# A change to a kernel

A Trainium2 kernel in Tile for eight cores. Each change is traced through the code before it is run; then its result is given, and at the end why.

## The inputs

From the reference program:

~~~python
kernel_name = 'mk_adj_preln_d2_adj_r2_700eb2'
~~~

The reference program's inputs, by name, type and shape, before any split over the cores:

~~~text
x: bfloat16 [6144, 128]
adj: bfloat16 [6144, 6144]
L0_gnn_u: bfloat16 [6144, 2]
L0_gnn_W1: bfloat16 [128, 128]
L0_gnn_b1: bfloat16 [128]
L0_gnn_W2: bfloat16 [128, 128]
L0_gnn_b2: bfloat16 [128]
L0_gnn_Wg: bfloat16 [256, 128]
L0_gnn_bg: bfloat16 [128]
L0_gnn_Wn: bfloat16 [128, 2]
L0_gnn_bn: bfloat16 [2]
L0_gnn_g_in: bfloat16 [128]
L0_gnn_b_in: bfloat16 [128]
L0_gnn_g_out: bfloat16 [128]
L0_gnn_b_out: bfloat16 [128]
L1_gnn_W: bfloat16 [128, 128]
L1_gnn_b: bfloat16 [128]
L1_gnn_a_s: bfloat16 [128, 1]
L1_gnn_a_r: bfloat16 [128, 1]
~~~

## The kernel

This version passes the check below.

~~~python
import heapq
from concourse import mybir
import concourse.bass as bass
A = mybir.AluOpType
F = mybir.ActivationFunctionType
BF = mybir.dt.bfloat16
F32 = mybir.dt.float32
R8 = ("core_a", "core_b", "hbm")
NT = 6
NJ = 48
HW = 132
NA = 4
def input_shard_spec():
    return {"adj": (R8, None), "x": (R8, None), "L0_gnn_u": (R8, None)}
def row(ap):
    return ap.rearrange("(o d) -> o d", o=1)
def col(ap):
    return ap.rearrange("(d o) -> d o", o=1)
def kernel(tc, ins, outs):
    nc = tc.nc
    V, S, T, G, SP = nc.vector, nc.scalar, nc.tensor, nc.gpsimd, nc.sync
    adj, out = ins["adj"], outs[0]
    groups = [list(range(8))]
    with tc.sbuf_pool(name="const", bufs=1) as cp, tc.sbuf_pool(name="big", bufs=1) as big, \
            tc.sbuf_pool(name="ep", bufs=2) as ep, tc.sbuf_pool(name="l1", bufs=3) as l1:
        def kt(shape, dt, name):
            return cp.tile(shape, dt, name=name)
        AT = big.tile([128, NT, NJ, 128], BF, name="AT")
        NM = big.tile([128, NT, NJ, 128], BF, name="NM")
        zall = big.tile([128, 8 * NT * 128], BF, name="zall")
        zv = zall[:].rearrange("p (r t d) -> p r t d", r=8, t=NT)
        hall = [big.tile([128, 8, NA, HW], BF, name="hallA"), big.tile([128, 8, NT - NA, HW], BF, name="hallB")]
        hmine = kt([128, NT, HW], BF, "hmine")
        zmine = kt([128, NT, 128], BF, "zmine")
        scr = NM[:, 2:4, :, :].rearrange("p a j q -> p (a j q)")
        pos = [0]
        def sc(dims, dt):
            n = 1
            for d in dims:
                n *= d
            w = n * (2 if dt == F32 else 1)
            ap = scr[:, pos[0]:pos[0] + w]
            pos[0] += w
            assert pos[0] <= 2 * NJ * 128
            if dt == F32:
                ap = ap.bitcast(F32)
            if len(dims) == 2:
                ap = ap.rearrange("p (a b) -> p a b", a=dims[0])
            return ap
        xb = sc([NT, 128], BF)
        ub = kt([128, NT, 2], BF, "ub")
        gin = sc([128], BF)
        bin_ = sc([128], BF)
        wnb = sc([128, 2], BF)
        bnr = kt([128, 2], BF, "bnr")
        SP.dma_start(out=xb, in_=ins["x"][:, :].rearrange("(t p) d -> p t d", p=128))
        SP.dma_start(out=ub[:], in_=ins["L0_gnn_u"][:, :].rearrange("(t p) d -> p t d", p=128))
        SP.dma_start(out=wnb, in_=ins["L0_gnn_Wn"][:, :].partition_broadcast(128))
        SP.dma_start(out=gin, in_=ins["L0_gnn_g_in"][:].partition_broadcast(128))
        SP.dma_start(out=bin_, in_=ins["L0_gnn_b_in"][:].partition_broadcast(128))
        SP.dma_start(out=bnr[:], in_=ins["L0_gnn_bn"][:].partition_broadcast(128))
        w1 = sc([128], BF)
        SP.dma_start(out=w1, in_=ins["L0_gnn_W1"][:, :])
        an = [NM[:, 4, :, :], NM[:, 5, :, :]]
        SP.dma_start(out=an[0], in_=adj[0:128, :].rearrange("p (j q) -> p j q", q=128))
        w2 = sc([128], BF)
        wg = sc([2, 128], BF)
        wl = sc([128], BF)
        asr = kt([128, 2], BF, "asr")
        bl1 = kt([128, 1], BF, "bl1")
        brow = kt([1, 4, 128], BF, "brow")
        gout = kt([128, 128], BF, "gout")
        bout = sc([128], BF)
        for k, nm in enumerate(("L0_gnn_b1", "L0_gnn_bg", "L0_gnn_b2", "L1_gnn_b")):
            SP.dma_start(out=brow[:, k, :], in_=row(ins[nm][:]))
        SP.dma_start(out=w2, in_=ins["L0_gnn_W2"][:, :])
        SP.dma_start(out=wg, in_=ins["L0_gnn_Wg"][:, :].rearrange("(k p) d -> p k d", p=128))
        SP.dma_start(out=wl, in_=ins["L1_gnn_W"][:, :])
        SP.dma_start(out=an[1], in_=adj[128:256, :].rearrange("p (j q) -> p j q", q=128))
        SP.dma_start(out=asr[:, 0:1], in_=ins["L1_gnn_a_r"][:, :])
        SP.dma_start(out=asr[:, 1:2], in_=ins["L1_gnn_a_s"][:, :])
        SP.dma_start(out=bl1[:], in_=col(ins["L1_gnn_b"][:]))
        SP.dma_start(out=gout[:], in_=ins["L0_gnn_g_out"][:].partition_broadcast(128))
        SP.dma_start(out=bout, in_=ins["L0_gnn_b_out"][:].partition_broadcast(128))
        ident = kt([128, 128], BF, "ident")
        ones = kt([128, 128], BF, "ones")
        mhalf = kt([128, NT], F32, "mhalf")
        zrow = kt([1, 400], BF, "zrow")
        G.memset(mhalf[:], -0.5)
        G.memset(ident[:], 0.0)
        G.affine_select(out=ident[:], in_=ident[:], compare_op=A.not_equal, fill=1.0, base=0,
                        pattern=[[-1, 128]], channel_multiplier=1)
        G.memset(ones[:], 1.0)
        G.memset(zrow[:], 0.0)
        G.memset(hmine[:, :, 131:132], 0.0)
        pv_ = tc.psum_pool(name="pv", bufs=1)
        pv = pv_.__enter__()
        pe_ = tc.psum_pool(name="pe", bufs=2)
        pe = pe_.__enter__()
        ph_ = tc.psum_pool(name="ph", bufs=1)
        ph = ph_.__enter__()
        pn_ = tc.psum_pool(name="pn", bufs=1)
        pn = pn_.__enter__()
        def rstd(dst, var_ap, n):
            V.tensor_scalar(out=dst, in0=var_ap, scalar1=1e-5, scalar2=None, op0=A.add)
            return G.tensor_tensor(out=dst, in0=dst, in1=mhalf[:, 0:n], op=A.pow)
        def stats(src, n, st, mv, rs):
            for t in range(n):
                V.bn_stats(out=st[:, t, :], in_=src[:, t, :])
            for t in range(n):
                V.bn_aggr(out=mv[:, t, :], in_=st[:, t, :])
            return rstd(rs, mv[:, 0:n, 1], n)
        def warm(n, pw=None):
            pw = pw or pe.tile([128, 384], F32, name="pq")
            for k in range(n):
                T.matmul(pw[:], lhsT=ones[:], rhs=ones[:, None, :].to_broadcast([128, 3, 128]), start=True, stop=True)
            return pw
        pw = warm(32)
        wk = lambda n, shape: kt([128] + shape, F32, n)
        uc = wk("uc", [NT, 2])
        gd = wk("gd", [NT])
        cb = wk("cb", [4])
        st1, mv1, rs1, nm1 = wk("st1", [NT, 6]), wk("mv1", [NT, 2]), wk("rs1", [NT]), wk("nm1", [NT])
        st2, mv2, rs2 = wk("st2", [NT, 6]), wk("mv2", [NT, 2]), wk("rs2", [NT])
        dot, gate = wk("dot", [NT]), wk("gate", [NT])
        gateb = kt([128, NT], BF, "gateb")
        h = sc([NT, 128], F32)
        hb = kt([128, NT, 128], BF, "hb")
        xn = sc([NT, 128], BF)
        wd = sc([128], F32)
        wdg = sc([128], F32)
        junk = sc([128], F32)
        V.tensor_scalar(out=uc[:], in0=ub[:], scalar1=1e-10, scalar2=1.0, op0=A.max, op1=A.min)
        S.activation(out=uc[:], in_=uc[:], func=F.Ln)
        V.tensor_scalar(out=uc[:], in0=uc[:], scalar1=-1.0, scalar2=1e-10, op0=A.mult, op1=A.add)
        S.activation(out=uc[:], in_=uc[:], func=F.Ln)
        hv = [slice(0, 3), slice(3, 6)]
        for s_ in hv:
            stats(xb[:, s_, :], 3, st1[:, s_, :], mv1[:, s_, :], rs1[:, s_])
        V.tensor_tensor(out=wd, in0=wnb[:, :, 1], in1=wnb[:, :, 0], op=A.subtract)
        V.scalar_tensor_tensor(out=wdg, in0=wd, scalar=1.0, in1=gin, op0=A.mult, op1=A.mult, accum_out=cb[:, 0:1])
        V.scalar_tensor_tensor(out=junk, in0=wd, scalar=1.0, in1=bin_, op0=A.mult, op1=A.mult, accum_out=cb[:, 1:2])
        for s_ in hv:
            V.scalar_tensor_tensor(out=nm1[:, s_], in0=mv1[:, s_, 0], scalar=-1.0, in1=rs1[:, s_], op0=A.mult, op1=A.mult)
            for t in range(s_.start, s_.stop):
                S.activation(out=h[:, t, :], in_=xb[:, t, :], func=F.Relu, scale=rs1[:, t:t + 1], bias=nm1[:, t:t + 1])
        V.tensor_tensor(out=gd[:], in0=uc[:, :, 1], in1=uc[:, :, 0], op=A.subtract)
        V.tensor_tensor(out=cb[:, 2:3], in0=bnr[:, 0:1], in1=bnr[:, 1:2], op=A.subtract)
        V.tensor_tensor(out=cb[:, 2:3], in0=cb[:, 2:3], in1=cb[:, 1:2], op=A.subtract)
        V.tensor_scalar(out=gd[:], in0=gd[:], scalar1=cb[:, 2:3], scalar2=None, op0=A.add)
        V.tensor_scalar(out=cb[:, 3:4], in0=cb[:, 0:1], scalar1=-1.0, scalar2=None, op0=A.mult)
        for s_ in hv:
            hold = stats(h[:, s_, :], 3, st2[:, s_, :], mv2[:, s_, :], rs2[:, s_])
            for t in range(s_.start, s_.stop):
                V.scalar_tensor_tensor(out=junk, in0=h[:, t, :], scalar=1.0, in1=wdg, op0=A.mult, op1=A.mult,
                                       accum_out=dot[:, t:t + 1])
            V.scalar_tensor_tensor(out=dot[:, s_], in0=mv2[:, s_, 0], scalar=cb[:, 3:4], in1=dot[:, s_],
                                   op0=A.mult, op1=A.add)
        for s_ in hv:
            V.tensor_tensor(out=dot[:, s_], in0=dot[:, s_], in1=rs2[:, s_], op=A.mult)
            V.tensor_tensor(out=gate[:, s_], in0=dot[:, s_], in1=gd[:, s_], op=A.is_gt)
            for t in range(s_.start, s_.stop):
                V.tensor_scalar(out=xn[:, t, :], in0=h[:, t, :], scalar1=mv2[:, t, 0:1], scalar2=rs2[:, t:t + 1],
                                op0=A.subtract, op1=A.mult)
            V.tensor_tensor(out=xn[:, s_, :], in0=xn[:, s_, :], in1=gin[:, None, :].to_broadcast([128, 3, 128]), op=A.mult)
            V.tensor_tensor(out=xn[:, s_, :], in0=xn[:, s_, :], in1=bin_[:, None, :].to_broadcast([128, 3, 128]), op=A.add)
            for t in range(s_.start, s_.stop):
                V.tensor_scalar(out=zmine[:, t, :], in0=xn[:, t, :], scalar1=gate[:, t:t + 1], scalar2=None, op0=A.mult)
        tc.hold_ready_signals(groups, hold.ins)
        with tc.collective(replica_groups=groups, shared_outs=[zall[:]], sems=1) as cc:
            inc = cc.remote_dma_broadcast_einops(zv, zmine[:], remote_sem=cc.sems[0],
                                                 repeat="R p t d -> S p R t d")
            cc.wait_inc(cc.sems[0], inc, acquire=[zall[:]])
        rhs1 = kt([128, 3, 128], BF, "rhs1")
        rhs2 = kt([128, 3, 128], BF, "rhs2")
        rb = kt([1, 3, 128], BF, "rb")
        wcat = kt([128, 130], BF, "wcat")
        wsb = kt([128, 128], BF, "wsb")
        bcat = kt([1, 130], BF, "bcat")
        sb0 = kt([128, 1], F32, "sb0")
        xnT = kt([128, NT, 128], BF, "xnT")
        gbc = kt([128, NT, 128], BF, "gbc")
        x1 = kt([128, NT, 128], F32, "x1")
        for k, c1, c2 in ((0, 0.5, -0.5), (2, 0.5, 0.5)):
            G.tensor_scalar(out=rhs1[:, k, :], in0=w1, scalar1=c1, scalar2=None, op0=A.mult)
            G.tensor_scalar(out=rhs2[:, k, :], in0=w2, scalar1=c2, scalar2=None, op0=A.mult)
        G.tensor_copy(out=rhs1[:, 1, :], in_=wg[:, 0, :])
        G.tensor_copy(out=rhs2[:, 1, :], in_=wg[:, 1, :])
        G.tensor_tensor(out=x1[:], in0=xb, in1=bout[:, None, :].to_broadcast([128, NT, 128]), op=A.add)
        G.tensor_tensor(out=rb[:, 0, :], in0=brow[:, 0, :], in1=brow[:, 2, :], op=A.subtract)
        G.tensor_scalar(out=rb[:, 0, :], in0=rb[:, 0, :], scalar1=0.5, scalar2=None, op0=A.mult)
        G.tensor_copy(out=rb[:, 1, :], in_=brow[:, 1, :])
        G.tensor_tensor(out=rb[:, 2, :], in0=brow[:, 0, :], in1=brow[:, 2, :], op=A.add)
        G.tensor_scalar(out=rb[:, 2, :], in0=rb[:, 2, :], scalar1=0.5, scalar2=None, op0=A.mult)
        G.memset(wcat[:, 128:129], 0.0)
        G.memset(bcat[:, 128:129], 1.0)
        G.tensor_copy(out=bcat[:, 0:128], in_=brow[:, 3, :])
        S.copy(out=hb[:], in_=h)
        V.tensor_copy(out=gateb[:], in_=gate[:])
        with tc.psum_pool(name="ptr", bufs=2) as ptr:
            def nat(it):
                for b in range(6):
                    pt = ptr.tile([128, 8, 128], BF, name="ptr")
                    for k in range(8):
                        T.transpose(pt[:, k, :], an[it][:, b * 8 + k, :], ident[:])
                    if it == 0 and b < 4 or b % 2:
                        S.copy(out=AT[:, it, b * 8:b * 8 + 8, :], in_=pt[:])
                    else:
                        V.tensor_copy(out=AT[:, it, b * 8:b * 8 + 8, :], in_=pt[:])
            nat(0)
            pt = ptr.tile([128, 8, 128], BF, name="ptr")
            for t in range(NT):
                T.transpose(pt[:, t, :], xn[:, t, :], ident[:])
            T.transpose(pt[:, 6, :], wl, ident[:])
            V.tensor_copy(out=xnT[:], in_=pt[:, 0:NT, :])
            V.tensor_copy(out=wcat[:, 0:128], in_=pt[:, 6, :])
            nat(1)
            for half in range(2):
                pg = pe.tile([128, 384], F32, name="pq")
                for t in range(3):
                    T.matmul(pg[:, t * 128:(t + 1) * 128], lhsT=gateb[:, 3 * half + t:3 * half + t + 1].to_broadcast([128, 128]),
                             rhs=ident[:], start=True, stop=True)
                S.copy(out=gbc[:, 3 * half:3 * half + 3, :], in_=pg[:])
            pa = pe.tile([128, 384], F32, name="pq")
            T.matmul(pa[:, 0:2], lhsT=wl, rhs=asr[:], start=True, stop=True)
            T.matmul(pa[:, 2:3], lhsT=bl1[:].to_broadcast([128, 128]), rhs=asr[:, 1:2], start=True, stop=True)
            T.matmul(pa[0:1, 4:5], lhsT=bl1[:], rhs=asr[:, 0:1], start=True, stop=True)
            S.copy(out=wcat[:, 129:130], in_=pa[:, 0:1])
            S.copy(out=wsb[:], in_=pa[:, 1:2].to_broadcast([128, 128]))
            S.copy(out=sb0[:], in_=pa[:, 2:3])
            S.copy(out=bcat[:, 129:130], in_=pa[0:1, 4:5])
        pacc_ = tc.psum_pool(name="pacc", bufs=1)
        pacc = pacc_.__enter__()
        sbc = kt([128, NT, 128], BF, "sbc")
        s025 = kt([128, NT, 128], BF, "s025")
        stf, mvf, rsf = wk("stf", [NT, 6]), wk("mvf", [NT, 2]), wk("rsf", [NT])
        stg, mvg, rsg = wk("stg", [NT, 6]), wk("mvg", [NT, 2]), wk("rsg", [NT])
        def negmask(it):
            for q in range(6):
                js = slice(8 * q, 8 * q + 8)
                V.tensor_scalar(out=NM[:, it, js, :], in0=AT[:, it, js, :], scalar1=0.0, scalar2=-1.0, op0=A.is_gt, op1=A.add)
                yield 0.55
        vt = pv.tile([128, 4, 128], F32, name="vt")
        pneg = []
        n_det = 3 * NJ
        det = [0]
        def nat5():
            for it in range(2, NT - 1):
                SP.dma_start_transpose(out=AT[:, it, :, :], in_=adj[it * 128:(it + 1) * 128, :])
            SP.dma_start(out=an[1], in_=adj[640:768, :].rearrange("p (j q) -> p j q", q=128))
            yield 22.7
            for b in range(6):
                pt = pn.tile([128, 8, 128], BF, name="pn")
                for k in range(8):
                    T.transpose(pt[:, k, :], an[1][:, b * 8 + k, :], ident[:])
                S.copy(out=AT[:, 5, b * 8:b * 8 + 8, :], in_=pt[:])
                yield 0.9
            pneg.append(pn.tile([128, 8, 128], BF, name="pn")[:, 0:2, :].rearrange("p a b -> p (a b)").bitcast(F32))
        def detect(n):
            for _ in range(n):
                k = det[0]
                det[0] += 1
                T.matmul(pneg[0], lhsT=NM[:, k // NJ, k % NJ, :], rhs=AT[:, k // NJ, k % NJ, :], start=(k == 0),
                         stop=(k == n_det - 1))
        def layer0(t):
            v2 = vt[:, t % 2, :]
            pq = pe.tile([128, 384], F32, name="pq")
            T.matmul(pq[:], lhsT=ones[0:1, :], rhs=rb[:], start=True, stop=False)
            T.matmul(pq[:, 256:384], lhsT=ident[:], rhs=hb[:, t, :], start=False, stop=False)
            T.matmul(pq[:], lhsT=xnT[:, t, :], rhs=rhs1[:], start=False, stop=False)
            for j in range(NJ):
                T.matmul(v2, lhsT=zv[:, j // NT, j % NT, :], rhs=AT[:, t, j, :], start=(j == 0), stop=(j == NJ - 1))
                if j % 8 == 7:
                    yield 0.53
            v2b = ep.tile([128, 128], BF, name="v2b")
            th = ep.tile([128, 128], F32, name="th")
            f = ep.tile([128, 128], F32, name="f")
            y = ep.tile([128, 128], F32, name="y")
            h1 = ep.tile([128, 128], BF, name="h1")
            h1T = ep.tile([128, 128], BF, name="h1T")
            V.tensor_tensor(out=v2b[:], in0=v2, in1=gbc[:, t, :], op=A.mult)
            yield 0.35
            T.matmul(pq[:], lhsT=v2b[:], rhs=rhs2[:], start=False, stop=True)
            yield 0.4
            S.activation(out=th[:], in_=pq[:, 128:256], func=F.Tanh, scale=0.5)
            yield 0.35
            V.tensor_tensor(out=f[:], in0=th[:], in1=pq[:, 0:128], op=A.mult)
            yield 0.33
            V.tensor_tensor(out=f[:], in0=f[:], in1=pq[:, 256:384], op=A.add)
            yield 0.33
            V.bn_stats(out=stf[:, t, :], in_=f[:])
            yield 0.33
            V.bn_aggr(out=mvf[:, t, :], in_=stf[:, t, :])
            yield 0.2
            rstd(rsf[:, t:t + 1], mvf[:, t:t + 1, 1], 1)
            V.scalar_tensor_tensor(out=y[:], in0=f[:], scalar=mvf[:, t, 0:1], in1=gout[:], op0=A.subtract, op1=A.mult)
            yield 0.85
            V.scalar_tensor_tensor(out=x1[:, t, :], in0=y[:], scalar=rsf[:, t:t + 1], in1=x1[:, t, :], op0=A.mult, op1=A.add)
            yield 0.33
            V.bn_stats(out=stg[:, t, :], in_=x1[:, t, :])
            yield 0.33
            V.bn_aggr(out=mvg[:, t, :], in_=stg[:, t, :])
            yield 0.2
            pows.append(rstd(rsg[:, t:t + 1], mvg[:, t:t + 1, 1], 1))
            yield 0.85
            V.tensor_scalar(out=h1[:], in0=x1[:, t, :], scalar1=mvg[:, t, 0:1], scalar2=rsg[:, t:t + 1], op0=A.subtract, op1=A.mult)
            yield 0.4
            p = ph.tile([128, 512], F32, name="ph")
            hT = p[:, 448:512].bitcast(BF)
            T.transpose(hT, h1[:], ident[:])
            yield 0.3
            V.tensor_scalar(out=h1T[:], in0=hT, scalar1=0.0, scalar2=None, op0=A.max)
            yield 0.3
            T.matmul(p[:, 0:130], lhsT=ones[0:1, :], rhs=bcat[:], start=True, stop=False)
            T.matmul(p[:, 0:130], lhsT=h1T[:], rhs=wcat[:], start=False, stop=True)
            T.matmul(p[:, 256:384], lhsT=wsb[:], rhs=h1T[:], start=True, stop=True)
            yield 0.5
            S.copy(out=hmine[:, t, 0:130], in_=p[:, 0:130])
            S.activation(out=sbc[:, t, :], in_=p[:, 256:384], func=F.Identity, bias=sb0[:])
            yield 0.35
            V.tensor_tensor(out=hmine[:, t, 130:131], in0=p[:, 129:130], in1=hmine[:, t, 129:130], op=A.subtract)
            yield 0.25
            V.tensor_scalar(out=s025[:, t, :], in0=sbc[:, t, :], scalar1=0.25, scalar2=None, op0=A.mult)
            done.append(t)
        done = []
        quiet = [0]
        pows = []
        def exchange(dst, src):
            with tc.collective(replica_groups=groups, shared_outs=[dst], sems=1) as cc:
                inc = cc.remote_dma_broadcast_einops(dst, src, remote_sem=cc.sems[0], repeat="R p t d -> S p R t d")
                cc.wait_inc(cc.sems[0], inc, acquire=[dst])
        rneg = [kt([128, 8, NA], F32, "rnegA"), kt([128, 8, NT - NA], F32, "rnegB")]
        rpos = [kt([128, 8, NA], F32, "rposA"), kt([128, 8, NT - NA], F32, "rposB")]
        def rvec(g):
            V.tensor_tensor(out=rpos[g][:], in0=hall[g][:, :, :, 129], in1=hall[g][:, :, :, 130], op=A.add)
            V.tensor_scalar(out=rneg[g][:], in0=rpos[g][:], scalar1=-1.0, scalar2=None, op0=A.mult)
            V.tensor_scalar(out=rpos[g][:], in0=rpos[g][:], scalar1=1.25, scalar2=None, op0=A.mult)
        acc = [pacc.tile([128, 3, 129], F32, name="acc%d" % g) for g in range(2)]
        for g in range(2):
            T.matmul(acc[g][:], lhsT=zrow[:, 0:128], rhs=zrow[:, 0:387], start=True, stop=False, skip_group_check=True)
        class Chunk:
            def __init__(self, n, jts, i0, ni, pc):
                self.jts, self.i0, self.ni, self.w, self.pc, self.nj = jts, i0, ni, ni * 128, pc, len(jts)
                self.m = zall[:, (n % 6) * 1024:(n % 6) * 1024 + 1024]
                self.sl = slice(i0, i0 + ni)
                self.m4 = self.m.rearrange("p (b a q) -> p b a q", a=ni, b=self.nj)
                self.m3 = self.m.rearrange("p (b c) -> p b c", b=self.nj)
            def jcol(self, k):
                g, r, t = self.jts[k]
                return r * NT + NA * g + t
            def scores(self):
                for k, (g, r, t) in enumerate(self.jts):
                    V.tensor_scalar(out=self.m4[:, k], in0=sbc[:, self.sl, :], scalar1=rneg[g][:, r, t:t + 1],
                                    scalar2=rpos[g][:, r, t:t + 1], op0=A.max, op1=A.add)
            def add(self):
                sv = s025[:, self.sl, :].rearrange("p a q -> p (a q)")
                for eng, lo, hi in ((G, 0, self.pc), (V, self.pc, self.w)):
                    eng.tensor_tensor(out=self.m3[:, :, lo:hi], in0=self.m3[:, :, lo:hi],
                                      in1=sv[:, None, lo:hi].to_broadcast([128, self.nj, hi - lo]), op=A.add)
            def mult(self):
                k = 0
                while k < self.nj:
                    e = k + 1
                    while e < self.nj and self.jcol(e) == self.jcol(e - 1) + 1:
                        e += 1
                    j0 = self.jcol(k)
                    V.tensor_tensor(out=self.m4[:, k:e], in0=self.m4[:, k:e],
                                    in1=AT[:, self.sl, j0:j0 + e - k, :].rearrange("p a b q -> p b a q"), op=A.mult)
                    k = e
            def expo(self):
                self.p = l1.tile([128, 1024], BF, name="p", bufs=4)
                S.activation(out=self.p[:], in_=self.m, func=F.Exp, scale=0.8)
            def pe(self, last):
                p4 = self.p[:].rearrange("p (b a q) -> p b a q", a=self.ni, b=self.nj)
                for k, (g, r, t0) in enumerate(self.jts):
                    rhs = hall[g][:, r, t0, 0:129]
                    for a in range(self.ni):
                        t = self.i0 + a
                        T.matmul(acc[t // 3][:, t % 3, :], lhsT=NM[:, t, self.jcol(k), :], rhs=rhs, start=False,
                                 stop=False, skip_group_check=True)
                        T.matmul(acc[t // 3][:, t % 3, :], lhsT=p4[:, k, a, :], rhs=rhs, start=False,
                                 stop=last and k == self.nj - 1, skip_group_check=True)
        om = lambda t: zmine[:, t, :] if t < NA else hmine[:, t, 0:128]
        rd, okd = wk("rd", [NT]), wk("okd", [NT])
        negs = wk("negs", [40])
        bad = wk("bad", [4])
        D_LO, D_HI = 0.04, 1e30
        def finish(ts):
            for t in ts:
                V.reciprocal(out=rd[:, t:t + 1], in_=acc[t // 3][:, t % 3, 128:129])
                V.scalar_tensor_tensor(out=om(t), in0=acc[t // 3][:, t % 3, 0:128], scalar=rd[:, t:t + 1],
                                       in1=x1[:, t, :], op0=A.mult, op1=A.add)
        def check_rows(t0, t1):
            for a, b in ((t0, min(t1, 3)), (max(t0, 3), t1)):
                if a < b:
                    D = acc[a // 3][:, a % 3:a % 3 + b - a, 128]
                    V.tensor_scalar(out=okd[:, a:b], in0=D, scalar1=D_HI, scalar2=None, op0=A.is_le)
                    V.scalar_tensor_tensor(out=okd[:, a:b], in0=D, scalar=D_LO, in1=okd[:, a:b], op0=A.is_ge, op1=A.mult)
        def send(g):
            i0, ni, w, src = ((0, NA, 128, zmine[:, 0:NA, :]), (NA, NT - NA, HW, hmine[:, NA:NT, :]))[g]
            ov = NM[:, g, :, :].rearrange("p a b -> p (a b)")[:, 0:8 * ni * w].rearrange("p (r t d) -> p r t d", r=8, t=ni)
            exchange(ov, src)
            orow = out[:, :].rearrange("(r t p) d -> p r t d", r=8, p=128)
            for t in range(ni):
                SP.dma_start(out=orow[:, :, i0 + t, :], in_=ov[:, :, t, 0:128])
            return ov
        def negscan(k):
            t, j = 3 + k // 12, (k % 12) * 4
            S.activation(out=vt[:], in_=AT[:, t, j:j + 4, :], func=F.Relu, scale=-1.0, accum_out=negs[:, k:k + 1])
        def neg_flag():
            V.scalar_tensor_tensor(out=vt[:, 0, :], in0=pneg[0], scalar=1.0, in1=ident[:], op0=A.mult, op1=A.mult,
                                   accum_out=negs[:, 36:37])
            V.tensor_reduce(out=bad[:, 0:1], in_=negs[:, 0:37], axis=mybir.AxisListType.X, op=A.add)
            V.tensor_scalar(out=bad[:, 0:1], in0=bad[:, 0:1], scalar1=0.0, scalar2=None, op0=A.is_gt)
            V.tensor_scalar(out=bad[:, 0:1], in0=bad[:, 0:1], scalar1=-1.0, scalar2=None, op0=A.mult)
        def row_flag():
            V.tensor_reduce(out=bad[:, 1:2], in_=okd[:], axis=mybir.AxisListType.X, op=A.add)
            V.tensor_scalar(out=hmine[:, NA:NT, 128], in0=bad[:, 1:2].to_broadcast([128, 2]), scalar1=bad[:, 0:1],
                            scalar2=float(NT), op0=A.add, op1=A.not_equal)
        def fallback():
            flat = lambda ap: ap.rearrange("p a j q -> p (a j q)")
            X = flat(NM[:, 2:4]).bitcast(F32).rearrange("p (j q) -> p j q", q=128)
            tmp = flat(NM[:, 4:5]).bitcast(F32)
            U = tmp[:, 0:1024].rearrange("p (j q) -> p j q", q=128)
            M1 = tmp[:, 1024:2048].rearrange("p (j q) -> p j q", q=128)
            rall = tmp[:, 2048:2096]
            mx = tmp[:, 2112:2240]
            mrow = tmp[:, 2240:2241]
            mxb = tmp[:, 2304:2368].bitcast(BF)
            dg = tmp[:, 2368:2432].bitcast(BF)
            pb = NM[:, 5]
            rv = rall.rearrange("p (r t) -> p r t", t=NT)
            for g, sl in ((0, slice(0, NA)), (1, slice(NA, NT))):
                V.tensor_scalar(out=rv[:, :, sl], in0=rneg[g][:], scalar1=-1.0, scalar2=None, op0=A.mult)
            pm, pT = fps[:, 0:128], fps[:, 256:320].bitcast(BF)
            for t in range(NT):
                for q in range(6):
                    js = slice(8 * q, 8 * q + 8)
                    V.tensor_tensor(out=U, in0=sbc[:, t, None, :].to_broadcast([128, 8, 128]),
                                    in1=rall[:, js, None].to_broadcast([128, 8, 128]), op=A.add)
                    V.scalar_tensor_tensor(out=U, in0=U, scalar=0.2, in1=U, op0=A.mult, op1=A.max)
                    V.tensor_tensor(out=U, in0=U, in1=AT[:, t, js, :], op=A.mult)
                    V.tensor_scalar(out=M1, in0=AT[:, t, js, :], scalar1=0.0, scalar2=-1.0, op0=A.is_gt, op1=A.add)
                    V.scalar_tensor_tensor(out=U, in0=M1, scalar=1.0, in1=U, op0=A.add, op1=A.mult)
                    V.scalar_tensor_tensor(out=X[:, js, :], in0=M1, scalar=9e15, in1=U, op0=A.mult, op1=A.add)
                V.tensor_reduce(out=mx, in_=X.rearrange("p j q -> p q j"), axis=mybir.AxisListType.X, op=A.max)
                V.tensor_copy(out=mxb, in_=mx)
                T.transpose(pT, mxb, ident[:])
                V.tensor_reduce(out=mrow, in_=pT, axis=mybir.AxisListType.X, op=A.max)
                V.tensor_scalar(out=dg, in0=ident[:], scalar1=mrow, scalar2=None, op0=A.mult)
                T.matmul(pm, lhsT=ones[:], rhs=dg, start=True, stop=True)
                V.tensor_tensor(out=X, in0=X, in1=pm[:, None, :].to_broadcast([128, NJ, 128]), op=A.subtract)
                S.activation(out=pb, in_=X, func=F.Exp)
                for j in range(NJ):
                    r, tt = j // NT, j % NT
                    rhs = hall[0][:, r, tt, 0:129] if tt < NA else hall[1][:, r, tt - NA, 0:129]
                    T.matmul(acc[t // 3][:, t % 3, :], lhsT=pb[:, j, :], rhs=rhs, start=(j == 0), stop=(j == NJ - 1),
                             skip_group_check=True)
                finish([t])
        specs = [([(0, r, t0), (0, r, t0 + 1)], 0, NA, 352) for r in range(8) for t0 in (0, 2)]
        specs += [([(1, r, 0), (1, r, 1)], 0, NA, 352) for r in range(8)]
        n1 = len(specs)
        specs += [([(0, r, t) for t in range(4)], NA, 2, 216) for r in range(8)]
        specs += [([(1, r + e, t) for e in range(2) for t in range(2)], NA, 2, 216) for r in range(0, 8, 2)]
        n2 = len(specs)
        LAG = 2
        heap = []
        def at(time, gen):
            heapq.heappush(heap, (time, len(heap) + order[0], gen))
            order[0] += 100
        order = [0]
        chunks = []
        def attention():
            for s_ in range(n2 + LAG):
                if s_ < n2:
                    chunks.append(Chunk(s_, *specs[s_]))
                    chunks[s_].scores()
                    yield 0.4
                    chunks[s_].add()
                    yield 0.3
                c_ = s_ - LAG
                if c_ >= 0:
                    chunks[c_].mult()
                    yield 0.3
                    chunks[c_].expo()
                    detect(4 if c_ < 6 else 5 if c_ < 30 else 0)
                    for k in range(6 * (c_ - 6) // 5, 6 * (c_ - 5) // 5):
                        negscan(k) if k >= 0 else None
                    chunks[c_].pe(c_ in (n1 - 1, n2 - 1))
                    yield 0.5
                if c_ == n1 + 1:
                    finish(range(0, NA))
                    check_rows(0, NA)
                if c_ == n1 + 4:
                    send(0)
            neg_flag()
            finish(range(NA, NT))
            check_rows(NA, NT)
            row_flag()
        def slow(gen, skip, factor):
            for k, dt in enumerate(gen):
                yield dt if k < skip else dt * factor
        for t, start, f in ((0, 30.0, 1.0), (1, 33.3, 1.0), (2, 36.7, 1.0), (3, 42.0, 1.0), (4, 47.5, 1.0), (5, 56.0, 1.4)):
            at(start, slow(layer0(t), 6, f))
        for t, start, f in ((0, 31.0, 1.0), (1, 36.5, 1.0), (2, 41.0, 1.0), (3, 46.5, 1.0), (4, 66.0, 4.0), (5, 80.0, 4.0)):
            at(start, slow(negmask(t), 0, f))
        at(30.0, nat5())
        def exch(g):
            while len(done) < (NA, NT)[g]:
                yield 0.1
            exchange(hall[g][:], hmine[:, (0, NA)[g]:(NA, NT)[g], :])
            quiet[0] = (0, 3)[g]
            yield (3.4, 9.0)[g]
            rvec(g)
        at(50.0, exch(0))
        at(56.5, attention())
        at(60.0, exch(1))
        with tc.manual_schedule():
            while heap:
                time, o, gen = heapq.heappop(heap)
                try:
                    dt = next(gen)
                    heapq.heappush(heap, (time + dt, o, gen))
                except StopIteration:
                    pass
            assert det[0] == n_det, det
            ovb = send(1)
            fps = ph.tile([128, 512], F32, name="ph")
            flg = kt([128, 8], BF, "flg")
            flag = kt([1, 1], mybir.dt.int32, "flag")
            V.tensor_copy(out=flg[:], in_=ovb[:, :, 0, 128])
            T.matmul(fps[0:1, 400:408], lhsT=ones[:, 0:1], rhs=flg[:], start=True, stop=True)
            V.tensor_reduce(out=bad[0:1, 2:3], in_=fps[0:1, 400:408], axis=mybir.AxisListType.X, op=A.max)
            V.tensor_scalar(out=flag[:], in0=bad[0:1, 2:3], scalar1=0.0, scalar2=None, op0=A.is_gt)
        redo = nc.values_load(flag[0:1, 0:1], min_val=0, max_val=1)
        with tc.If(redo > 0):
            fallback()
            send(0)
            send(1)
        for c in (pacc_, pn_, ph_, pe_, pv_):
            c.__exit__(None, None, None)
~~~

## The check

Each version is built for the chip and then run in the instruction-level simulator with its race detector on. The run must end, and the outputs must be finite and agree with the reference within bounds. A version can fail by a data race, a semaphore race, a deadlock, NaN or inf, wrong values, a read of memory that it has not written, or a refusal by the build. The simulator fills memory that was never written with NaN and refuses most reads of bytes that still belong to an earlier tile. Tile gives a tile its slot at its first write; tiles of one tag take their slots in the order in which the code first writes them, while other ready work may be reordered; a deadlock over slots is found when the kernel is built.

## Change 1, to the kernel above

~~~diff
--- before.py
+++ after.py
@@ -203,6 +203,8 @@
                     pt = ptr.tile([128, 8, 128], BF, name="ptr")
                     for k in range(8):
                         T.transpose(pt[:, k, :], an[it][:, b * 8 + k, :], ident[:])
+                    if it == 1:
+                        warm(2, pw)
                     if it == 0 and b < 4 or b % 2:
                         S.copy(out=AT[:, it, b * 8:b * 8 + 8, :], in_=pt[:])
                     else:
@@ -237,24 +239,28 @@
         stg, mvg, rsg = wk("stg", [NT, 6]), wk("mvg", [NT, 2]), wk("rsg", [NT])
         def negmask(it):
             for q in range(6):
+                if it > 3 and q:
+                    yield 'none', 0.0, 2.0
                 js = slice(8 * q, 8 * q + 8)
                 V.tensor_scalar(out=NM[:, it, js, :], in0=AT[:, it, js, :], scalar1=0.0, scalar2=-1.0, op0=A.is_gt, op1=A.add)
-                yield 0.55
+                yield 'V', 0.335, 0.0
         vt = pv.tile([128, 4, 128], F32, name="vt")
         pneg = []
+        cnt = dict(agg=0, f=0)
         n_det = 3 * NJ
         det = [0]
         def nat5():
             for it in range(2, NT - 1):
                 SP.dma_start_transpose(out=AT[:, it, :, :], in_=adj[it * 128:(it + 1) * 128, :])
             SP.dma_start(out=an[1], in_=adj[640:768, :].rearrange("p (j q) -> p j q", q=128))
-            yield 22.7
+            yield 'SP', 0.0, 22.7
             for b in range(6):
                 pt = pn.tile([128, 8, 128], BF, name="pn")
                 for k in range(8):
                     T.transpose(pt[:, k, :], an[1][:, b * 8 + k, :], ident[:])
+                yield 'PE', 0.53, 0.2
                 S.copy(out=AT[:, 5, b * 8:b * 8 + 8, :], in_=pt[:])
-                yield 0.9
+                yield 'S', 0.9, -0.5
             pneg.append(pn.tile([128, 8, 128], BF, name="pn")[:, 0:2, :].rearrange("p a b -> p (a b)").bitcast(F32))
         def detect(n):
             for _ in range(n):
@@ -263,6 +269,8 @@
                 T.matmul(pneg[0], lhsT=NM[:, k // NJ, k % NJ, :], rhs=AT[:, k // NJ, k % NJ, :], start=(k == 0),
                          stop=(k == n_det - 1))
         def layer0(t):
+            while cnt["agg"] < t or cnt["f"] < t - 1:
+                yield 'none', 0.0, 0.05
             v2 = vt[:, t % 2, :]
             pq = pe.tile([128, 384], F32, name="pq")
             T.matmul(pq[:], lhsT=ones[0:1, :], rhs=rb[:], start=True, stop=False)
@@ -271,7 +279,8 @@
             for j in range(NJ):
                 T.matmul(v2, lhsT=zv[:, j // NT, j % NT, :], rhs=AT[:, t, j, :], start=(j == 0), stop=(j == NJ - 1))
                 if j % 8 == 7:
-                    yield 0.53
+                    yield 'PE', 0.53, 0
+            cnt["agg"] += 1
             v2b = ep.tile([128, 128], BF, name="v2b")
             th = ep.tile([128, 128], F32, name="th")
             f = ep.tile([128, 128], F32, name="f")
@@ -279,47 +288,50 @@
             h1 = ep.tile([128, 128], BF, name="h1")
             h1T = ep.tile([128, 128], BF, name="h1T")
             V.tensor_tensor(out=v2b[:], in0=v2, in1=gbc[:, t, :], op=A.mult)
-            yield 0.35
+            yield 'V', 0.2, 0.13
             T.matmul(pq[:], lhsT=v2b[:], rhs=rhs2[:], start=False, stop=True)
-            yield 0.4
+            yield 'PE', 0.2, 0.2
             S.activation(out=th[:], in_=pq[:, 128:256], func=F.Tanh, scale=0.5)
-            yield 0.35
+            yield 'S', 0.16, 0.16
             V.tensor_tensor(out=f[:], in0=th[:], in1=pq[:, 0:128], op=A.mult)
-            yield 0.33
+            yield 'V', 0.2, 0.13
             V.tensor_tensor(out=f[:], in0=f[:], in1=pq[:, 256:384], op=A.add)
-            yield 0.33
+            yield 'V', 0.2, 0.13
+            cnt["f"] += 1
             V.bn_stats(out=stf[:, t, :], in_=f[:])
-            yield 0.33
+            yield 'V', 0.2, 0.13
             V.bn_aggr(out=mvf[:, t, :], in_=stf[:, t, :])
-            yield 0.2
+            yield 'V', 0.08, 0.13
             rstd(rsf[:, t:t + 1], mvf[:, t:t + 1, 1], 1)
             V.scalar_tensor_tensor(out=y[:], in0=f[:], scalar=mvf[:, t, 0:1], in1=gout[:], op0=A.subtract, op1=A.mult)
-            yield 0.85
+            yield 'V', 0.33, 0.4
             V.scalar_tensor_tensor(out=x1[:, t, :], in0=y[:], scalar=rsf[:, t:t + 1], in1=x1[:, t, :], op0=A.mult, op1=A.add)
-            yield 0.33
+            yield 'V', 0.26, 0.13
             V.bn_stats(out=stg[:, t, :], in_=x1[:, t, :])
-            yield 0.33
+            yield 'V', 0.2, 0.13
             V.bn_aggr(out=mvg[:, t, :], in_=stg[:, t, :])
-            yield 0.2
+            yield 'V', 0.08, 0.13
             pows.append(rstd(rsg[:, t:t + 1], mvg[:, t:t + 1, 1], 1))
-            yield 0.85
+            yield 'V', 0.07, 0.75
             V.tensor_scalar(out=h1[:], in0=x1[:, t, :], scalar1=mvg[:, t, 0:1], scalar2=rsg[:, t:t + 1], op0=A.subtract, op1=A.mult)
-            yield 0.4
+            yield 'V', 0.26, 0.13
+            while len(done) < t:
+                yield 'none', 0.0, 0.05
             p = ph.tile([128, 512], F32, name="ph")
             hT = p[:, 448:512].bitcast(BF)
             T.transpose(hT, h1[:], ident[:])
-            yield 0.3
+            yield 'PE', 0.07, 0.2
             V.tensor_scalar(out=h1T[:], in0=hT, scalar1=0.0, scalar2=None, op0=A.max)
-            yield 0.3
+            yield 'V', 0.13, 0.13
             T.matmul(p[:, 0:130], lhsT=ones[0:1, :], rhs=bcat[:], start=True, stop=False)
             T.matmul(p[:, 0:130], lhsT=h1T[:], rhs=wcat[:], start=False, stop=True)
             T.matmul(p[:, 256:384], lhsT=wsb[:], rhs=h1T[:], start=True, stop=True)
-            yield 0.5
+            yield 'PE', 0.33, 0.2
             S.copy(out=hmine[:, t, 0:130], in_=p[:, 0:130])
             S.activation(out=sbc[:, t, :], in_=p[:, 256:384], func=F.Identity, bias=sb0[:])
-            yield 0.35
+            yield 'S', 0.41, 0.15
             V.tensor_tensor(out=hmine[:, t, 130:131], in0=p[:, 129:130], in1=hmine[:, t, 129:130], op=A.subtract)
-            yield 0.25
+            yield 'V', 0.07, 0.13
             V.tensor_scalar(out=s025[:, t, :], in0=sbc[:, t, :], scalar1=0.25, scalar2=None, op0=A.mult)
             done.append(t)
         done = []
@@ -336,8 +348,6 @@
             V.tensor_scalar(out=rneg[g][:], in0=rpos[g][:], scalar1=-1.0, scalar2=None, op0=A.mult)
             V.tensor_scalar(out=rpos[g][:], in0=rpos[g][:], scalar1=1.25, scalar2=None, op0=A.mult)
         acc = [pacc.tile([128, 3, 129], F32, name="acc%d" % g) for g in range(2)]
-        for g in range(2):
-            T.matmul(acc[g][:], lhsT=zrow[:, 0:128], rhs=zrow[:, 0:387], start=True, stop=False, skip_group_check=True)
         class Chunk:
             def __init__(self, n, jts, i0, ni, pc):
                 self.jts, self.i0, self.ni, self.w, self.pc, self.nj = jts, i0, ni, ni * 128, pc, len(jts)
@@ -475,19 +485,18 @@
                 if s_ < n2:
                     chunks.append(Chunk(s_, *specs[s_]))
                     chunks[s_].scores()
-                    yield 0.4
+                    yield 'V', 0.65, 0
                     chunks[s_].add()
-                    yield 0.3
+                    yield 'V', 0.24 if chunks[s_].pc else 0.6, 0
                 c_ = s_ - LAG
                 if c_ >= 0:
                     chunks[c_].mult()
-                    yield 0.3
+                    yield 'V', 0.6, 0
                     chunks[c_].expo()
                     detect(4 if c_ < 6 else 5 if c_ < 30 else 0)
                     for k in range(6 * (c_ - 6) // 5, 6 * (c_ - 5) // 5):
                         negscan(k) if k >= 0 else None
                     chunks[c_].pe(c_ in (n1 - 1, n2 - 1))
-                    yield 0.5
                 if c_ == n1 + 1:
                     finish(range(0, NA))
                     check_rows(0, NA)
@@ -497,30 +506,47 @@
             finish(range(NA, NT))
             check_rows(NA, NT)
             row_flag()
-        def slow(gen, skip, factor):
-            for k, dt in enumerate(gen):
-                yield dt if k < skip else dt * factor
-        for t, start, f in ((0, 30.0, 1.0), (1, 33.3, 1.0), (2, 36.7, 1.0), (3, 42.0, 1.0), (4, 47.5, 1.0), (5, 56.0, 1.4)):
-            at(start, slow(layer0(t), 6, f))
-        for t, start, f in ((0, 31.0, 1.0), (1, 36.5, 1.0), (2, 41.0, 1.0), (3, 46.5, 1.0), (4, 66.0, 4.0), (5, 80.0, 4.0)):
-            at(start, slow(negmask(t), 0, f))
-        at(30.0, nat5())
+        free = dict(PE=30.0, V=30.0, S=30.0, SP=0.0, none=0.0)
+        start_c = [False]
+        def keep_warm():
+            while not start_c[0]:
+                if free["PE"] <= now[0] + 0.05:
+                    for _ in range(4):
+                        T.matmul(acc[1][:, 0, 0:128], lhsT=ones[:], rhs=ones[:], start=True, stop=True, skip_group_check=True)
+                    yield 'PE', 0.27, 0.1
+                else:
+                    yield 'none', 0.0, 0.2
         def exch(g):
             while len(done) < (NA, NT)[g]:
-                yield 0.1
+                yield 'none', 0.0, 0.1
             exchange(hall[g][:], hmine[:, (0, NA)[g]:(NA, NT)[g], :])
             quiet[0] = (0, 3)[g]
-            yield (3.4, 9.0)[g]
+            yield 'none', 0.0, (4.5, 8.0)[g]
             rvec(g)
+            if g == 0:
+                yield 'V', 0.4, 0.2
+                start_c[0] = True
+                for k in range(2):
+                    T.matmul(acc[k][:], lhsT=zrow[:, 0:128], rhs=zrow[:, 0:387], start=True, stop=False, skip_group_check=True)
+                at(now[0], attention())
+        now = [0.0]
+        for t, start in enumerate((31.0, 31.1, 36.0, 41.8, 47.4, 55.5)):
+            at(start, layer0(t))
+        for t, start in ((0, 31.0), (1, 34.0), (2, 37.5), (3, 43.5), (4, 66.0), (5, 70.0)):
+            at(start, negmask(t))
+        at(30.0, nat5())
+        at(30.5, keep_warm())
         at(50.0, exch(0))
-        at(56.5, attention())
         at(60.0, exch(1))
         with tc.manual_schedule():
             while heap:
                 time, o, gen = heapq.heappop(heap)
+                now[0] = time
                 try:
-                    dt = next(gen)
-                    heapq.heappush(heap, (time + dt, o, gen))
+                    eng, dur, lat = next(gen)
+                    begin = max(time, free[eng])
+                    free[eng] = begin + dur if eng != "none" else 0.0
+                    heapq.heappush(heap, (begin + dur + lat, o, gen))
                 except StopIteration:
                     pass
             assert det[0] == n_det, det
~~~

### Trace

1. The hunks, in order.
- nat: `warm(2, pw)` in each of the six trips of `nat(1)`; PSUM tile `pw`, tag `pq`, two slots.
- negmask, nat5, layer0, attention, exch: yields become (engine, duration, latency); copies and maths are unchanged.
- layer0: gates on `cnt["agg"]`, `cnt["f"]` and `len(done) < t`. Touches tags `pq`, `ph`, the `ep` tags and bank `vt`.
- The zeroing matmuls of `acc` move into `exch(0)`, which also starts attention.
- keep_warm: new matmuls into `acc[1][:, 0, 0:128]`.
- Driver: start times and the `free` model, so emission order changes everywhere inside `manual_schedule`.

2. `warm(2, pw)`: does it upset tag `pq`? `pw` has the first slot, `pg` of half 0 the second, and `pg` of half 1 needs `pw` released. The last `pw` write is in `nat(1)`, b=5, written before any `pg`, and it depends only on `ones`. No cycle. The output is 384 fp32 = 1536 bytes in one bank, start and stop both set, and nobody reads it.

3. layer0 entry. Layer t needs the `pq` slot of layer t-2, whose last reader is the `f` add. `cnt["f"] += 1` follows that add, and `cnt["f"] < t - 1` blocks until layers 0..t-2 have emitted it. For `vt`, the start at j=0 clears the has_written bits of the whole bank, as the Trainium skill says under PSUM, so layer t-1 must have finished accumulating. `cnt["agg"] < t` holds this, and the `v2b` read is emitted in the same step as the increment. Data survives, since only bits are cleared.

4. `ph` has one slot. The last access of layer t-1 is the `hmine[:, t, 130:131]` op, emitted before `done.append(t)`. `while len(done) < t` stands before `p = ph.tile`. Do the gates block each other? Layer t waits only on lower layers and layer 0 waits on none, so they all end.

5. The heap by hand, as later orders depend on it. keep_warm slips 0.27 between groups when it polls within 0.05 of PE becoming free. Layer 0: g0 31.14–31.67, a warm block to 31.94, g1 to 32.47, and so on; aggregation ends 35.67, not 34.2. Layer 1 runs about 35.7–39.9, layer 2 39.9–43.85, layer 3 43.9–48.5, layer 4 48.55 to about 52.8. Layer 5 starts at its 55.5, with agg=5 and f=4 (reached near 50.5).

6. `ep` slots follow: layer 2 writes `h1` near 50.3, while layer 0 transposed its own near 42.7. Layer 3 writes near 53.6, layer 1 transposed near 46.9. Layers 4 and 5 are later still. `f` and `y` of layer t-2 are retired within about 2 µs of the f gate, whereas layer t first aggregates for over 3 µs.

7. When does attention start? Layer 3's tail: f sums until 50.5, `h1` emitted 53.6, transpose near 54, then PE, ScalarE (sharing with nat5 copies) and VectorE, so done reaches 4 near 56.3–57. `exch(0)` adds 4.5, then rvec 0.6: attention at about 61.4–62.

8. Is `pneg` filled before the first `detect`? An empty list would be an index error while building. nat5 resumes at 52.7; each trip takes 0.53+0.2 on PE and 0.4 on ScalarE, 1.13 without contention. With layer 5 from 55.5: b2 near 55.1, b3 56.3, b4 57.9, b5 59.5 and the append near 61.1; at 1.66 for every trip it would be 62.7. The first `detect` comes after three scores, three adds and one mult: 61.4 + 2.67 + 0.6 = 64.7. The margin is about 2 to 3.5 µs, so the list is filled.

9. `zall`: chunk n writes columns of j = 8n..8n+7, which layer 5 reads through `zv`. Layer 5 emits its six groups at about 55.5, 56.3, 56.8, 57.9, 58.4, 59.4. Chunk 0 scores at 61.4 or later and chunk 5 near 67. All reads are emitted before the writes, so Tile orders write after read. Even one warm block and one transpose batch per group (1.33 each) puts the last group near 62.2, well before chunk 5.

10. `rvec(1)` before chunk 16's scores? Layer 5 aggregates to about 60–60.5; its chain is 6.9 plus at most 13 waits of 0.65 on VectorE, so done=6 falls at 72 to 76 and `rvec(1)` at 80 to 84. Chunk 16: 61.4 + 2×0.89 + 14×1.49 = 84, plus about 2 for layer 5's VectorE ops and up to 4 for the negmasks: about 88–90. The order holds, and each wait of layer 5 implies further VectorE work inserted before attention.

11. negmask. Masks 0..3 end by about 46.5; the first chunk's `pe` comes near 64.7. Mask 2 overwrites `scr` at 37.5, whose readers were all written before the manual schedule; `AT[:, 2]` is issued by nat5 at 30.0. Mask 4 runs from 66 in steps of about 2.3 or more, mask 5 from 70 to about 86. Mask 5 overwrites `an[1]` after nat5's last transpose (near 60) and reads `AT[:, 5]` after its last copy. Rows 4 and 5 are first used in `pe` of chunk 24, past 95. negscan's whole-bank `vt` write starts at c=6, near 73, after layer 5's `v2b`.

12. acc. keep_warm writes bank `acc1` with start=True. `start_c[0] = True` is set in the same step that emits the zero matmuls, and the loop tests it before any further emission, so no warm matmul follows them. All are TensorE, and the skill states that matmuls complete in program order. The zero matmul clears the bank's bits, writes 387 zero columns and sets their bits; later start=False matmuls accumulate. Both banks are zeroed before `at(now[0], attention())`. The operands `ones` and `zrow` were memset earlier.

13. Driver mechanics: `now` is bound before the heap runs; every generator yields triples; order keys differ by hundreds, so generators are never compared. `'S', 0.9, -0.5` still moves time forward by 0.4. `det` totals 6×4 + 24×5 = 144 as asserted. Collective order (exch 0, exch 1 near 76, `send(0)` at c=28, `send(1)`) is the same on every core, since the model does not depend on data.

14. Weighing. No fault was found. The riskiest new dependence is `detect` on `pneg[0]`, closed by `yield 'none', 0.0, (4.5, 8.0)[g]` delaying attention past nat5's append; next comes chunk 16 against `rvec(1)`. The hand timing carries error below those margins. A pass is expected.

Verdict before the run: it passes the check (chance of passing: 82 in 100).

### Result

The version passed the check.

## Why change 1 passed

A near version deadlocked:

~~~text
concourse.bass_interp.DeadlockException: Deadlock detected!
Tile pq_632 (needed by I-633, InstMatmult from kernel.py::273) is waiting for a slot of tag 'pq' (without tag= or offset=, a tile's tag is its name) of pool 'pe' (bufs=2); all of that tag's slots are held by pq_524, pq_537.
If the tiles on a line above must be live at the same time, raise bufs= for their tag or give some of them another tag.
Core 0, ins I-634, InstMatmult from kernel.py::274 deadlocked waiting for instruction I-633, InstMatmult from kernel.py::273 to start in instruction I-634
[cut]
~~~

From that version to this one:

~~~diff
--- before.py
+++ after.py
@@ -247,4 +247,5 @@
         vt = pv.tile([128, 4, 128], F32, name="vt")
         pneg = []
+        cnt = dict(agg=0, f=0)
         n_det = 3 * NJ
         det = [0]
@@ -269,4 +270,6 @@
                          stop=(k == n_det - 1))
         def layer0(t):
+            while cnt["agg"] < t or cnt["f"] < t - 1:
+                yield 'none', 0.0, 0.05
             v2 = vt[:, t % 2, :]
             pq = pe.tile([128, 384], F32, name="pq")
@@ -278,4 +281,5 @@
                 if j % 8 == 7:
                     yield 'PE', 0.53, 0
+            cnt["agg"] += 1
             v2b = ep.tile([128, 128], BF, name="v2b")
             th = ep.tile([128, 128], F32, name="th")
@@ -294,4 +298,5 @@
             V.tensor_tensor(out=f[:], in0=f[:], in1=pq[:, 256:384], op=A.add)
             yield 'V', 0.2, 0.13
+            cnt["f"] += 1
             V.bn_stats(out=stf[:, t, :], in_=f[:])
             yield 'V', 0.2, 0.13
@@ -311,4 +316,6 @@
             V.tensor_scalar(out=h1[:], in0=x1[:, t, :], scalar1=mvg[:, t, 0:1], scalar2=rsg[:, t:t + 1], op0=A.subtract, op1=A.mult)
             yield 'V', 0.26, 0.13
+            while len(done) < t:
+                yield 'none', 0.0, 0.05
             p = ph.tile([128, 512], F32, name="ph")
             hT = p[:, 448:512].bitcast(BF)
~~~

The place easiest to break is tag `pq`: pool `pe` has two slots, and every layer holds one until its `f` add. `T.matmul(pq[:], lhsT=v2b[:], rhs=rhs2[:], start=False, stop=True)` sits on the same tensor queue as the next layers' first matmuls.

In the near version layers 0 and 1 start at 31.0 and 31.1 and share the tensor engine. Their twelve aggregation groups of 0.53 need 6.36, so the second ends at 37.36 or later; taking turns, layer 0's last group is the eleventh and ends at 36.83 or later, while layer 2 starts at 36.0. Its first `pq` matmul is therefore emitted before layer 0's `rhs2` matmul. It waits for a slot that only the work queued behind it can free. The message says so: `pq_632` waits, and both slots are held by `pq_524` and `pq_537`, likely layers 0 and 1.

`while cnt["agg"] < t or cnt["f"] < t - 1` prevents this: layer t emits nothing until layer t-2's last `pq` read has been emitted. The deciding rule is slots in written order with a two-slot tag, inside `manual_schedule`, where the tensor queue keeps the order written; it comes from the message, the stated check and the code.

The `agg` half also keeps layer t's `start` from clearing has_written bits in the `vt` bank during layer t-1's accumulation. The skill's PSUM page gives that rule; wrong sums without the gate are not run.

On a chip. No chip run of this version is shown, and a pass in the simulator leaves that open.

The trace in hindsight. The forecast was right. Step 3 decided it: it tied `pq` reuse to layer t-2's `f` add and the `vt` bank to `cnt["agg"]`. Recounted: 61.4 + 2.67 + 0.6 = 64.67, 6×4 + 24×5 = 144, thirteen VectorE waits, a 6.94 chain. 

Step 14 ranked `pneg` and `rvec(1)` as riskiest; the near run shows that the `pq` gate carried the nearer danger. The pass settles the open timing margins of steps 8 and 10 as far as emission order goes, not the estimated times themselves. Steps 5 to 11 rested on hand estimates of queue contention.

To carry over. When emission order of interleaved generators changes, check for each tag with few slots that the last reader of the tile to be evicted, and every matmul feeding it, is emitted before the next tile's first write on the same in-order engine.
